# A change to a kernel

A Trainium2 kernel in raw Bass. Each change is traced through the code before it is run; then its result is given, and at the end why.

## The inputs

From the reference program:

~~~python
kernel_name = 'mk_decoder_postln_d2_seqx_r8_b56b14'
~~~

The reference program's inputs, by name, type and shape:

~~~text
x: float32 [4, 512, 128]
ctx_1024: float32 [4, 77, 128]
mask_BxSxS2_bf0: bool [4, 512, 77]
mask_Bx1xSxS2_ik1: int32 [4, 1, 512, 77]
L0_attn_in_proj_weight: float32 [384, 128]
L0_attn_in_proj_bias: float32 [384]
L0_attn_rel_pos_keys: float32 [33, 128]
L0_attn_out_w: float32 [128, 128]
L0_attn_out_b: float32 [128]
L0_xattn_Wq: float32 [128, 128]
L0_xattn_Wk: float32 [128, 128]
L0_xattn_Wv: float32 [128, 128]
L0_xattn_Wo: float32 [128, 128]
L0_ffn_ln_g: float32 [128]
L0_ffn_ln_b: float32 [128]
L0_ffn_bn_g: float32 [128]
L0_ffn_bn_b: float32 [128]
L0_ffn_bn_mean: float32 [128]
L0_ffn_bn_var: float32 [128]
L0_ffn_Wr: float32 [128, 8]
L0_ffn_br: float32 [8]
L0_ffn_W_down: float32 [8, 128, 64]
L0_ffn_b_down: float32 [8, 64]
L0_ffn_W_up: float32 [8, 64, 128]
L0_ffn_b_up: float32 [8, 128]
L1_attn_Wq: float32 [128, 128]
L1_attn_bq: float32 [128]
L1_attn_Wk: float32 [128, 128]
L1_attn_bk: float32 [128]
L1_attn_Wv: float32 [128, 128]
L1_attn_bv: float32 [128]
L1_attn_Wproj: float32 [16, 128]
L1_attn_log_bandwidth: float32 [16]
L1_xattn_WQ_w: float32 [128, 128]
L1_xattn_WQ_b: float32 [128]
L1_xattn_WK_w: float32 [128, 128]
L1_xattn_WK_b: float32 [128]
L1_xattn_WV_w: float32 [128, 128]
L1_xattn_WV_b: float32 [128]
L1_xattn_WO_w: float32 [128, 128]
L1_xattn_WO_b: float32 [128]
L1_ffn_ln1_w: float32 [2, 128]
L1_ffn_ln1_b: float32 [2, 128]
L1_ffn_ln2_w: float32 [2, 128]
L1_ffn_ln2_b: float32 [2, 128]
L1_ffn_wq: float32 [2, 128, 128]
L1_ffn_wk: float32 [2, 128, 128]
L1_ffn_wv: float32 [2, 128, 128]
L1_ffn_wo: float32 [2, 128, 128]
L1_ffn_bq: float32 [2, 128]
L1_ffn_bk: float32 [2, 128]
L1_ffn_bv: float32 [2, 128]
L1_ffn_bo: float32 [2, 128]
L1_ffn_gate_w: float32 [2, 128, 8]
L1_ffn_gate_b: float32 [2, 8]
L1_ffn_e_w1: float32 [2, 8, 128, 512]
L1_ffn_e_b1: float32 [2, 8, 512]
L1_ffn_e_w2: float32 [2, 8, 512, 128]
L1_ffn_e_b2: float32 [2, 8, 128]
~~~

## The kernel

This version passes the check below. Parts that the changes do not touch are left out, as marked.

~~~python
from contextlib import ExitStack
import numpy as np
import concourse.bass as bass
from concourse import mybir
F32 = mybir.dt.float32
BF16 = mybir.dt.bfloat16
I32 = mybir.dt.int32
U8 = mybir.dt.uint8
ALU = mybir.AluOpType
ACT = mybir.ActivationFunctionType
AX = mybir.AxisListType.X
B, S, D = 4, 512, 128
H, HD = 16, 8
T = S // 128
K2 = 77
E = 8
DFF = 512
# ... lines 18 to 20 left out
SCALE = float(HD) ** -0.5
# ... lines 22 to 25 left out
KP = HD * len(PAIRS)
MROW = 64
KM = MROW + 3
GROUP = 4
VW = 2 * GROUP * HD
G = H // GROUP
W = {n: i for i, n in enumerate(
    ["a_q", "a_k", "a_v", "a_o", "x0_q", "x0_k", "x0_v", "x0_o", "b_q", "b_k", "b_v",
     "x1_q", "x1_k", "x1_v", "x1_o", "s0_q", "s0_k", "s0_v", "s0_o", "s1_q", "s1_k", "s1_v", "s1_o"])}
C = {n: i for i, n in enumerate(
    ["a_q", "a_k", "ln_g", "ln_b", "bn_g", "bn_b", "bn_mean", "bn_var", "b_q", "b_k", "x1_q", "x1_k",
     "s0_g", "s0_b", "s0_q", "s0_k", "m0_g", "m0_b", "s1_g", "s1_b", "s1_q", "s1_k", "m1_g", "m1_b"])}
R = {n: i for i, n in enumerate(
    ["a_v", "a_o", "b_v", "x1_v", "x1_o", "s0_v", "s0_o", "s1_v", "s1_o"])}
# ... lines 40 to 42 left out
PER_GROUP = len(KEY_BANKS) // G
RING = 4
SLOTS = 8
TURN_AT = (6, 12, 23)
CROSS_BANKS = G * T
CROSS_TURN_AT = (1, 5, 9)
OUT_FROM = 11
SPREAD_BANKS = (0, 1, 5)
COPIES = [(0, 3, (0, 0)), (3, 2, (1, 0)), (5, 1, (2, 0))]
STACKED = 16 * len(COPIES)
# ... lines 53 to 59 stand in the diff
    "s": {"att": G, "q_split": 3, "q_parked": PARKED, "k_split": 3, "k_parked": PARKED,
          **{f"{what}_stacked{half}": STACKED for what in "qk" for half in range(2)},
          "tok_scores": G * len(MAX_BANKS), "maxed": G * len(MAX_BANKS), **{f"mstacked{g}": 16 for g in range(G)}, "mparts": G,
          "mturned": G, "mrows": G, "key_scores": len(KEY_BANKS), "probs": len(KEY_BANKS), "pv": len(KEY_BANKS)},
    "m": {"up": E * NB, "hid": E * NB, "down": E + 1, "acc": E + 1},
}
def build(nc, A, out):
    with ExitStack() as ctx:
        def sb(name, shape, dt=F32):
# ... lines 69 to 72 left out
        def sem(name):
            if name not in named:
                named[name] = phase.enter_context(nc.semaphore(name))
            return named[name]
        def after(p, name, count):
            return sem(f"{p[0]}_{name}"), count + (FIRST_LAYER[p[0]].get(name, 1) if p[1] == "1" else 0)
# ... lines 79 to 85 left out
        general = ctx.enter_context(nc.psum_tensor("general", [128, 2, 512], F32))
        scores = ctx.enter_context(nc.psum_tensor("scores", [128, 2, 1536], F32))
        def bank(i):
            return scores[:, i // 3, (i % 3) * 512:(i % 3) * 512 + 512]
        w = sb("w", [128, len(W), 128])
        cols = sb("cols", [128, len(C)])
        rows = sb("rows", [128, len(R), 128])
# ... lines 93 to 95 left out
        bw = sb("bw", [128, 6, H + G])
# ... lines 97 to 100 left out
        blk = sb("blk", [128, H])
        rel = sb("rel", [128, 7, H])
# ... lines 103 to 112 left out
        half = sb("half", [128, T])
# ... lines 114 to 116 left out
        xb = sb("xb", [128, T, 128])
        r = sb("r", [128, T, 128])
        nrm = sb("nrm", [128, T, 128])
# ... lines 120 to 124 left out
        ft = sb("ft", [128, S])
        q32 = sb("q32", [128, S])
        k32 = sb("k32", [128, S])
        qpart = sb("qpart", [128, 3, S], BF16)
        kpart = sb("kpart", [128, 3, S], BF16)
        qs = sb("qs", [128, H, S], BF16)
# ... lines 131 to 137 left out
        recip = sb("recip", [128, S])
        att = sb("att", [128, T, 128])
# ... lines 140 to 155 left out
        sm = sb("sm", [128, T, 4, H])
        smx = sb("smx", [128, T, H])
        zsum = sb("zsum", [128, 4])
        zb = sb("zb", [128, 128])
        lg = sb("lg", [128, 10, T, E])
        lm = sb("lm", [128, 10, T])
        wds = sb("wds", [128, HH])
        bds = sb("bds", [HH, 1])
        wus = sb("wus", [HH + 1, 128])
        hid = sb("hid", [HH + 1, S])
        cwt = k32[0:E, :].rearrange("p (t n) -> p t n", t=T)
        pick = sb("pick", [128, 2], I32)
        zk = sb("zk", [128, T, H])
# ... lines 169 to 179 stand in the diff
        qres = dist[:, 0, 0, :]
        kres = dist[:, 0, 1, :]
        sel = flat[0:96, 0:H * 128].rearrange("p (h n) -> p h n", h=H)
        tri = flat[:, H * 128:(H + 2) * 128].rearrange("p (a n) -> p a n", a=2)
        x1d = nc.dram_tensor("x1_scratch", (B, S, D), F32).ap()
        qd = nc.dram_tensor("q_scratch", (4, 3, HD, H, S), BF16).ap()
        kd = nc.dram_tensor("k_scratch", (2, 3, HD, H, S), BF16).ap()
        ckd = nc.dram_tensor("ck_scratch", (2, 3, HD, H, K2), BF16).ap()
# ... lines 188 to 194 left out
        def col(name):
            return cols[:, C[name]:C[name] + 1]
        def over_tiles(row):
            return row.unsqueeze(1).to_broadcast([128, T, 128])
        with nc.Block() as block:
            n_first = W["a_o"] + 1
            loads = [(ident[:], A["ident"]), (blk[:], A["blk"]), (tri, A["tri"]), (sel, A["sel"]),
                     (relcol[:], A["relcol"]), (bw[:, 0, :], A["bw"]), (cols[:], A["cols"]),
                     (w[:, 0:n_first, :], A["w"][:, 0:n_first, :]), (rows[:], A["rows"])]
            late = [(w[:, n_first:, :], A["w"][:, n_first:, :]), (gates[:], A["gates"]), (gate_rows[:], A["gate_rows"]),
                    (rev[:], A["rev"]), (wproj[:], A["wproj"]), (fold[:], A["fold"]), (wdown[:], A["wdown"]),
                    (bdown[:], A["bdown"]), (wup[:], A["wup"]), (b2[:], A["b2"]), (b1[:], A["b1"]),
                    (w1[:], A["w1"]), (w2[:], A["w2"])]
            @block.sync
            def _(sp):
# ... lines 210 to 214 left out
            def _(pool):
                chain = Chain(pool, "p_pool_chain")
                nc.gpsimd.memset(half[:], -0.5)
# ... lines 218 to 222 left out
                for j in range(GROUP):
                    one = slice(VW // 2 + j * HD, VW // 2 + (j + 1) * HD)
                    chain(nc.gpsimd.memset(cvalues[0:K2, :, j::GROUP, one], 1.0))
                chain(nc.gpsimd.memset(qs[:], 0.0))
                pool.wait_ge(sem("p_loaded"), n_loads)
                chain(nc.gpsimd.tensor_scalar(bnr[:, 0:1], col("bn_var"), EPS, None, ALU.add))
                chain(nc.gpsimd.tensor_tensor(bnr[:, 1:2], bnr[:, 0:1], half[:, 0:1], ALU.pow))
            @block.scalar
            def _(act):
# ... lines 232 to 234 left out
                nc.scalar.activation(bw[:, 2, :], bw[:, 1, :], ACT.Exp).then_inc(sem("p_exp"), 1)
                act.wait_ge(sem("p_exp"), 1)
                nc.scalar.activation(bw[:, 3, :], bw[:, 2, :], ACT.Ln, bias=1.0).then_inc(sem("p_ln"), 1)
            @block.vector
            def _(dve):
# ... lines 240 to 264 left out
        def norm_vector(dve, chain, n, src, dst):
            for t in range(T):
                i = nc.vector.bn_stats(st6[:, t, :], src[:, t, :])
            chain(i)
            for t in range(T):
                i = nc.vector.bn_aggr(mv[:, t, :], st6[:, t, :])
            i.then_inc(sem("ln_stats"), 1)
            dve.wait_ge(sem("ln_rstd"), n + 1)
            for t in range(T):
                i = nc.vector.tensor_scalar(dst[:, t, :], src[:, t, :], mv[:, t, 0:1], rstd[:, t:t + 1],
                                            ALU.subtract, ALU.mult)
            i.then_inc(sem("ln_done"), 1)
            dve.wait_ge(sem("ln_done"), n + 1)
        def norm_pool(pool, chain, n):
            pool.wait_ge(sem("ln_stats"), n + 1)
            chain(nc.gpsimd.tensor_scalar(var[:], mv[:, :, 1], EPS, None, ALU.add))
            nc.gpsimd.tensor_tensor(rstd[:], var[:], half[:], ALU.pow).then_inc(sem("ln_rstd"), 1)
        def turn(dst, src):
            for t in range(T):
                i = nc.tensor.transpose(dst[:, t * 128:(t + 1) * 128], src[:, t, :], ident[:])
            return i
        def project_tokens(dst, feat, weight, n=128):
            for t in range(T):
                i = nc.tensor.matmul(dst[:, t * n:(t + 1) * n], feat[:, t * 128:(t + 1) * 128], weight,
                                     start=True, stop=True)
            return i
        def weight(name):
            return w[:, W[name], :]
        def split(engine, chain, part, res, src, done):
            engine.tensor_copy(part[0], src).then_inc(done(1)[0], 1)
            chain.engine.wait_ge(*done(1))
            chain(engine.tensor_tensor(res, src, part[0], ALU.subtract))
            engine.tensor_copy(part[1], res).then_inc(done(2)[0], 1)
            chain.engine.wait_ge(*done(2))
            engine.tensor_tensor(part[2], res, part[1], ALU.subtract).then_inc(done(3)[0], 1)
        def park(sp, dst, part):
            return sp.dma_start(dst.rearrange("d h n -> h d n"), part)
        def stack_copy(sp, dst, parked, copy, side):
            first, n, part = copy
            src = parked.rearrange("i d h n -> i d (h n)")
            src = src[part[1]:part[1] + n].rearrange("i d m -> (i d) m") if side else \
                src[part[0]:part[0] + 1].to_broadcast([n, HD, src.shape[2]])
            return sp.dma_start(dst[first * HD:(first + n) * HD].rearrange("p h n -> p (h n)"), src)
        def place_values(dst, src, bias, tiles):
            for j in range(GROUP):
                if tiles:
                    o = dst[:, :, j::GROUP, j * HD:(j + 1) * HD]
                    i_ = src.rearrange("p t (g j d) -> p t g j d", j=GROUP, d=HD)[:, :, :, j, :]
                    b_ = bias.rearrange("p (g j d) -> p g j d", j=GROUP, d=HD)[:, :, j, :].unsqueeze(1)\
                        .to_broadcast([128, T, G, HD])
                else:
                    o = dst[:, j::GROUP, j * HD:(j + 1) * HD]
                    i_ = src.rearrange("p (g j d) -> p g j d", j=GROUP, d=HD)[:, :, j, :]
                    b_ = bias and bias[0].rearrange("p (g j d) -> p g j d", j=GROUP, d=HD)[:, :, j, :]
                i = nc.vector.tensor_copy(o, i_) if b_ is None else nc.vector.tensor_tensor(o, i_, b_, ALU.add)
# ... lines 320 to 416 stand in the diff
        nc.all_engine_barrier()
        def context_sync(sp, b):
            sp.dma_start(x[:], x1d[bass.ds(b, 1), :, :].rearrange("a (t p) n -> p (a t) n", p=128))\
                .then_inc(sem("x_loaded"), 16)
            sp.dma_start(cx[:], A["ctx"][bass.ds(b, 1), :, :].rearrange("a k n -> (a k) n"))\
                .then_inc(sem("cx_loaded"), 16)
            for dst, src in ((mask0, "mask0"), (mask1, "mask1")):
                sp.dma_start(dst[:], A[src][bass.ds(b, 1), :, :].rearrange("a (t p) k -> p (a t) k", p=128))\
                    .then_inc(sem("masks_loaded"), 16)
            for dst, src in ((mask0t, "mask0t"), (mask1t, "mask1t")):
                sp.dma_start(dst[:], A[src][bass.ds(b, 1), :, :].rearrange("a k s -> (a k) s"))\
# ... lines 428 to 432 left out
        def context_stack(sp, j):
            sp.wait_ge(sem(f"ck_parked{j}"), PARKED)
            for copy in COPIES:
                stack_copy(sp, cks[:, j], ckd[j], copy, 1).then_inc(sem(f"ck_stacked{j}"), 16)
        def context_tensor(pe):
# ... lines 438 to 440 left out
            for j in range(2):
                nc.tensor.matmul(bank(1 + j)[:, 0:K2], weight(f"x{j}_k"), cxt[:], start=True, stop=True)\
                    .then_inc(sem("ck"), 1)
            for j in range(2):
                nc.tensor.matmul(bank(3 + j)[0:K2, 0:128], cxt[:], weight(f"x{j}_v"), start=True, stop=True)\
                    .then_inc(sem("cv"), 1)
        def context_scalar(act):
            act.wait_ge(sem("cx_turned"), 1)
            nc.scalar.activation(cxt[:], bank(0)[:, 0:K2], ACT.Copy).then_inc(sem("cxt"), 1)
            act.wait_ge(sem("ck"), 1)
            nc.scalar.activation(ck32[:, 0, :], bank(1)[:, 0:K2], ACT.Copy).then_inc(sem("ck32"), 1)
            act.wait_ge(sem("ck"), 2)
            nc.scalar.activation(ck32[:, 1, :], bank(2)[:, 0:K2], ACT.Identity, bias=col("x1_k"))\
                .then_inc(sem("ck32"), 1)
        def context_pool(pool, chain):
# ... lines 456 to 460 left out
            nc.gpsimd.tensor_scalar(cbias[:, 0, :, :], mask0[:], -BIG, None, ALU.mult)
            nc.gpsimd.tensor_scalar(cbiast[:], mask0t[:], -BIG, None, ALU.mult)
            nc.gpsimd.tensor_scalar(cbias[:, 1, :, :], mask1[:], 0.0, -BIG, ALU.is_equal, ALU.mult)
            nc.gpsimd.tensor_scalar(opent[:], mask1t[:], 0.0, 0.5, ALU.is_equal, ALU.is_lt)
            nc.gpsimd.tensor_scalar(shut[:], mask1[:], 0.0, None, ALU.is_equal).then_inc(sem("masks_ready"), 1)
        def context_vector(dve, chain):
            dve.wait_ge(sem("cv"), 2)
            place_values(cvalues[0:K2, 0], bank(3)[0:K2, 0:128], None, False)
            place_values(cvalues[0:K2, 1], bank(4)[0:K2, 0:128], [rows[0:K2, R["x1_v"], :]], False)\
                .then_inc(sem("cvalues"), 1)
        def shut_vector(dve, chain):
            dve.wait_ge(sem("masks_ready"), 1)
            chain(nc.vector.tensor_reduce(anyshut[:], shut[:], AX, ALU.max))
            chain(nc.vector.tensor_scalar(anyshut[:], anyshut[:], -1.0, BIG, ALU.add, ALU.mult))
        def park_sync(sp, p, what, scratch, part):
# ... lines 476 to 487 stand in the diff
                .then_inc(sem(f"{p[0]}_mstacked{g}"), 16)
        def max_turned(g):
            return general[:, 1, :] if g < G - 1 else bank(4)
        def max_split_vector(dve, chain, p, g=0, heads=H):
            a = slice(g * heads, (g + 1) * heads)
            part = mparts[:].rearrange("p t i h -> p t (i h)")[:, :, 0:3 * heads]\
                .rearrange("p t (i h) -> p t i h", i=3)
            chain(nc.vector.tensor_copy(part[:, :, 0, :], negmax[:, :, a]))
            chain(nc.vector.tensor_tensor(mres[:, :, a], negmax[:, :, a], part[:, :, 0, :], ALU.subtract))
            chain(nc.vector.tensor_copy(part[:, :, 1, :], mres[:, :, a]))
            nc.vector.tensor_tensor(part[:, :, 2, :], mres[:, :, a], part[:, :, 1, :], ALU.subtract)\
                .then_inc(sem(f"{p[0]}_mparts"), 1)
        def max_turn_tensor(pe, p, dst, g=0, heads=H):
            pe.wait_ge(*after(p, "mparts", g + 1))
            for t in range(T):
                i = nc.tensor.matmul(dst[0:3 * heads, t * 128:(t + 1) * 128],
                                     mparts[:].rearrange("p t i h -> p t (i h)")[:, t, 0:3 * heads], identb[:],
                                     start=True, stop=True)
            i.then_inc(sem(f"{p[0]}_mturned"), 1)
        def max_rows_vector(dve, p, src, g=0, heads=H):
# ... lines 508 to 510 left out
            nc.vector.tensor_copy(mrows[0:3 * heads, g % 2, :], src[0:3 * heads, :]).then_inc(sem(f"{p[0]}_mrows"), 1)
# ... lines 512 to 514 left out
        def reciprocals(chain, side, tile=None):
            at = slice(0, S) if tile is None else slice(tile * 128, (tile + 1) * 128)
            chain(nc.vector.reciprocal(recip[:, at], general[:, side, at]))
        def attention_out(dve, chain, p, side, inverted=False):
            if side:
                dve.wait_ge(*after(p, "att", 2))
            if not inverted:
                reciprocals(chain, side)
            for g in (2 * side, 2 * side + 1):
                val, at = out_rows(g)
                nc.vector.tensor_tensor(ft[g * VW // 2:(g + 1) * VW // 2, :], val, recip[at:at + VW // 2, :], ALU.mult)\
                    .then_inc(sem(f"{p[0]}_att"), 1)
        def finish_tensor(pe, p, wo):
            pe.wait_ge(*after(p, "att", G))
            project_tokens(bank(1), ft, weight(wo)).then_inc(sem(f"{p[0]}_y"), 1)
        def cross_tensor(pe, j, ready, count):
            p = f"x{j}"
            pe.wait_ge(sem(ready), count)
            turn(general[:, 0, :], x).then_inc(sem(f"{p[0]}_turned"), 1)
            pe.wait_ge(*after(p, "ft", 1))
            nc.tensor.matmul(general[:, 1, :], weight(f"{p}_q"), ft[:], start=True, stop=True)\
                .then_inc(sem(f"{p[0]}_q"), 1)
            pe.wait_ge(sem("masks_ready"), 1)
            if j == 0:
# ... lines 539 to 545 stand in the diff
                    pe.wait_ge(*after(p, "maxed", n - 1))
                o = bank(4 + n % 2)
                nc.tensor.matmul(o[:, 0:GROUP * K2].rearrange("p (h k) -> p h k", k=K2), identb[:],
                                 cbias[:, j, t, :].unsqueeze(1).to_broadcast([128, GROUP, K2]),
                                 start=True, stop=False)
                for i in range(GROUP):
                    h = g * GROUP + i
                    last = nc.tensor.matmul(o[:, i * K2:(i + 1) * K2], qs[0:MROW, h, t * 128:(t + 1) * 128],
                                            cks[0:MROW, j, h, :], start=False, stop=(i == GROUP - 1))
                last.then_inc(sem("x_tok_scores"), 1)
            def turn_bank(g):
                if g == G - 1:
# ... lines 558 to 561 left out
            def key_scores(h):
# ... lines 563 to 565 left out
                if j == 0:
# ... lines 567 to 569 left out
                    nc.tensor.matmul(o, cks[:, j, h, :], qs[:, h, :], start=False, stop=True)\
                        .then_inc(sem("x_key_scores"), 1)
                else:
                    nc.tensor.matmul(o, cks[0:MROW, j, h, :], qs[0:MROW, h, :], start=True, stop=False,
                                     skip_group_check=True).then_inc(sem("x1_raw"), 1)
            def less_maximum(h):
# ... lines 576 to 578 left out
                nc.tensor.matmul(bank(h % RING)[0:K2, :], cks[MROW:128, j, h, :], qs[MROW:128, h, :],
                                 start=False, stop=True, skip_group_check=True)\
                    .then_inc(sem("x_key_scores"), 1)
            def weighted_values(h):
                pe.wait_ge(*after(p, "probs", h + 1))
                at = (h // GROUP % 2) * VW
                nc.tensor.matmul(general[at:at + VW, h // GROUP // 2, :], cvalues[:, j, h, :],
                                 probs[:, h % SLOTS, :], start=(h % GROUP == 0), stop=(h % GROUP == GROUP - 1))\
                    .then_inc(sem("x_pv"), 1)
            for n in range(T):
                max_bank(n)
# ... lines 590 to 595 stand in the diff
                if 2 * T + h < CROSS_BANKS:
                    max_bank(2 * T + h)
                if h < H:
                    key_scores(h)
                if j == 1 and 1 <= h <= H:
                    less_maximum(h - 1)
                if h >= 3:
                    weighted_values(h - 3)
            finish_tensor(pe, p, f"{p}_o")
        def cross_pool(pool, j):
            pool.wait_ge(*((sem("ln_done"), 4) if j else (sem("masks_ready"), 1)))
# ... lines 607 to 609 left out
        def cross_scalar(act, j):
            p = f"x{j}"
            act.wait_ge(*after(p, "turned", 1))
            nc.scalar.activation(ft[:], general[:, 0, :], ACT.Copy).then_inc(sem(f"{p[0]}_ft"), 1)
            act.wait_ge(*after(p, "q", 1))
            nc.scalar.activation(q32[:], general[:, 1, :], ACT.Identity, bias=(sc[:, 0:1] if j else 0.0), scale=SCALE)\
                .then_inc(sem(f"{p[0]}_q32"), 1)
            act.wait_ge(*after(p, "probs_set", 1))
            for h in range(H):
# ... lines 619 to 621 left out
                nc.scalar.activation(probs[0:K2, h % SLOTS, :], bank(h % RING)[0:K2, :], ACT.Exp)\
                    .then_inc(sem("x_probs"), 1)
        def cross_vector(dve, chain, j, n):
            p = f"x{j}"
            dve.wait_ge(*after(p, "q32", 1))
            split(nc.vector, chain, [qpart[:, i, :] for i in range(3)], qres, q32[:],
                  lambda n: after(p, "q_split", n))
            def reduce_bank(n):
                g, t = n // T, n % T
                dve.wait_ge(*after(p, "tok_scores", n + 1))
                nc.vector.tensor_reduce(rmax[:, t, g * GROUP:(g + 1) * GROUP],
                                        bank(4 + n % 2)[:, 0:GROUP * K2].rearrange("p (h k) -> p h k", k=K2),
                                        AX, ALU.max).then_inc(sem("x_maxed"), 1)
            def parts(g):
                dve.wait_ge(*after(p, "maxed", T * (g + 1)))
                a = slice(g * GROUP, (g + 1) * GROUP)
                if j == 1:
                    chain(nc.vector.tensor_tensor(rmax[:, :, a], rmax[:, :, a],
                                                  anyshut[:].unsqueeze(2).to_broadcast([128, T, GROUP]), ALU.max))
                chain(nc.vector.tensor_scalar(negmax[:, :, a], rmax[:, :, a], -BIG / 10, -1.0, ALU.max, ALU.mult))
# ... lines 642 to 648 left out
            for h in range(H):
# ... lines 650 to 654 left out
                if j == 1:
                    dve.wait_ge(sem("x1_raw"), h + 1)
                    o = bank(h % RING)[0:K2, :]
                    nc.vector.scalar_tensor_tensor(out=o, in0=o, scalar=-1e-9, in1=opent[:], op0=ALU.add,
                                                   op1=ALU.mult).then_inc(sem("x1_masked"), 1)
# ... lines 660 to 668 left out
            if j == 1:
                dve.wait_ge(*after(p, "xb", 1))
            chain(nc.vector.tensor_tensor(r[:], tok(bank(1)), (xb if j else x)[:], ALU.add))
            norm_vector(dve, chain, n, r, x)
        def ffn0_tensor(pe, n):
            pe.wait_ge(sem("ln_done"), n)
            turn(general[:, 0, :], nrm).then_inc(sem("f_turned"), 1)
# ... lines 676 to 679 left out
            nc.tensor.matmul(bank(2)[0:HH, :], wds[:], ft[:], start=True, stop=True).then_inc(sem("f_down"), 1)
# ... lines 681 to 686 left out
        def ffn0_scalar(act):
# ... lines 688 to 691 left out
            nc.scalar.activation(lg[:, 1, 0, :], lg[:, 1, 0, :], ACT.Exp).then_inc(sem("f_exp"), 1)
            act.wait_ge(sem("f_picked"), 1)
            act.wait_ge(sem("f_down"), 1)
            nc.scalar.activation(hid[0:HH, :], bank(2)[0:HH, :], ACT.Relu, bias=bds[:, 0:1]).then_inc(sem("f_hid"), 1)
# ... lines 696 to 702 left out
        def ffn0_vector(dve, chain, n):
# ... lines 704 to 708 left out
            nc.vector.tensor_copy(zb[:], zsum[:, 3:4].to_broadcast([128, 128])).then_inc(sem("f_zb"), 1)
# ... lines 710 to 740 left out
        def bump_tensor(pe, n):
            pe.wait_ge(sem("ln_done"), n)
            turn(general[:, 0, :], x).then_inc(sem("b_turned"), 1)
            pe.wait_ge(sem("b_ft"), 1)
            nc.tensor.matmul(general[:, 1, :], weight("b_k"), ft[:], start=True, stop=True).then_inc(sem("b_k"), 1)
            nc.tensor.matmul(bank(0), weight("b_q"), ft[:], start=True, stop=True).then_inc(sem("b_q"), 1)
            project_tokens(bank(1), ft, weight("b_v")).then_inc(sem("b_v"), 1)
            pe.wait_ge(sem("b_q32"), 1)
            nc.tensor.matmul(bank(2)[0:H, :], wproj[:], q32[:], start=True, stop=True).then_inc(sem("b_zq"), 1)
            pe.wait_ge(sem("b_k32"), 1)
            project_tokens(bank(3), k32, wproj[:], H).then_inc(sem("b_zk"), 1)
# ... lines 752 to 779 left out
            to_tokens(G - 1).then_inc(sem("b_y"), 1)
        def bump_scalar(act):
            act.wait_ge(sem("b_turned"), 1)
            nc.scalar.activation(ft[:], general[:, 0, :], ACT.Copy).then_inc(sem("b_ft"), 1)
            act.wait_ge(sem("b_k"), 1)
            nc.scalar.activation(k32[:], general[:, 1, :], ACT.Identity, bias=col("b_k")).then_inc(sem("b_k32"), 1)
            act.wait_ge(sem("b_q"), 1)
            nc.scalar.activation(q32[:], bank(0), ACT.Identity, bias=col("b_q")).then_inc(sem("b_q32"), 1)
# ... lines 788 to 792 left out
            for h in range(H):
# ... lines 794 to 796 left out
                for kb in range(T):
                    i = nc.scalar.activation(dist[:, h % 2, kb, :], bank(SPREAD_BANKS[h % len(SPREAD_BANKS)]), ACT.Abs,
                                             bias=zk[:, kb, h:h + 1])
# ... lines 800 to 803 left out
        def bump_vector(dve, chain, n):
            dve.wait_ge(sem("b_v"), 1)
            place_values(values, tok(bank(1)), rows[:, R["b_v"], :], True).then_inc(sem("b_vb"), 1)
# ... lines 807 to 815 left out
            nc.vector.tensor_scalar(zk[:], bank(3)[:, 0:T * H].rearrange("p (t h) -> p t h", t=T), -1.0, None,
                                    ALU.mult).then_inc(sem("b_zk_ready"), 1)
            for h in range(H):
# ... lines 819 to 821 left out
                nc.vector.tensor_scalar(hat[:, h % 2, :, :], dist[:, h % 2, :, :], bw[:, 1, h:h + 1],
                                        bw[:, 1, h:h + 1], ALU.min, ALU.subtract).then_inc(sem("b_hat"), 1)
# ... lines 824 to 826 left out
        def self_tensor(pe, l, n):
            p = f"s{l}"
            pe.wait_ge(sem("ln_done"), n)
            turn(general[:, 0, :], nrm).then_inc(sem(f"{p[0]}_turned"), 1)
            pe.wait_ge(*after(p, "ft", 1))
            nc.tensor.matmul(general[:, 1, :], weight(f"{p}_q"), ft[:], start=True, stop=True)\
                .then_inc(sem(f"{p[0]}_q"), 1)
            nc.tensor.matmul(bank(0), weight(f"{p}_k"), ft[:], start=True, stop=True).then_inc(sem(f"{p[0]}_k"), 1)
            project_tokens(bank(1), ft, weight(f"{p}_v")).then_inc(sem(f"{p[0]}_v"), 1)
            def half_stacked(half):
                for what in "qk":
                    pe.wait_ge(*after(p, f"{what}_stacked{half}", STACKED))
# ... lines 839 to 853 left out
            def turn_bank(g):
                if g == G - 1:
                    pe.wait_ge(*after(p, "maxed", G * len(MAX_BANKS)))
# ... lines 857 to 898 left out
        def self_scalar(act, l):
# ... lines 900 to 907 left out
            nc.scalar.activation(k32[:], bank(0), ACT.Identity, bias=col(f"{p}_k")).then_inc(sem(f"{p[0]}_k32"), 1)
            for u in range(len(KEY_BANKS)):
# ... lines 910 to 912 left out
                nc.scalar.activation(probs[:, u % SLOTS, :], bank(u % RING), ACT.Exp).then_inc(sem("s_probs"), 1)
        def self_vector(dve, chain, l, n):
            p = f"s{l}"
            norm_vector(dve, chain, n, x, nrm)
            dve.wait_ge(*after(p, "q32", 1))
            split(nc.vector, chain, [qpart[:, i, :] for i in range(3)], qres, q32[:],
                  lambda n: after(p, "q_split", n))
            dve.wait_ge(*after(p, "k32", 1))
# ... lines 921 to 923 left out
            place_values(values, tok(bank(1)), rows[:, R[f"{p}_v"], :], True).then_inc(sem("s_values"), 1)
            def reduce_bank(n):
# ... lines 926 to 928 left out
                nc.vector.tensor_reduce(rmax[:, t, g * GROUP + h0:g * GROUP + h0 + nh],
                                        bank(4 + n % 2)[:, 0:nh * kl].rearrange("p (h k) -> p h k", k=kl),
                                        AX, ALU.max).then_inc(sem("s_maxed"), 1)
# ... lines 932 to 936 left out
            def outputs(side):
                dve.wait_ge(*after(p, "pv", 2 * PER_GROUP * (side + 1)))
# ... lines 939 to 950 left out
            dve.wait_ge(*after(p, "xb", 1))
            chain(nc.vector.tensor_tensor(x[:], tok(bank(1)), xb[:], ALU.add))
        def moe_tensor(pe, l, n):
            p = f"m{l}"
            pe.wait_ge(sem("ln_done"), n)
            turn(general[:, 0, :], nrm).then_inc(sem(f"{p[0]}_turned"), 1)
            pe.wait_ge(*after(p, "ft", 1))
# ... lines 958 to 1003 left out
        def moe_scalar(act, l):
# ... lines 1005 to 1013 left out
            nc.scalar.activation(lm[:, 5, :], lm[:, 4, :], ACT.Exp).then_inc(sem(f"{p[0]}_exp"), 1)
            for e in range(2 if l else E):
                if e >= 2:
                    act.wait_ge(*after(p, "down", e if e > 2 else 1))
                for c in range(NB):
                    k = e * NB + c
                    act.wait_ge(*after(p, "up", k + 1))
                    nc.scalar.activation(hb[:, e % 2, c, :], bank(k % 6), ACT.Gelu,
                                         bias=chosen[:, e, 2 * DFF + c:2 * DFF + c + 1] if l else b1[:, e, c:c + 1]).then_inc(sem(f"{p[0]}_hid"), 1)
        def moe_vector(dve, chain, l, n):
            p = f"m{l}"
            norm_vector(dve, chain, n, x, nrm)
            if l:
                dve.wait_ge(*after(p, "ft", 1))
                chain(nc.vector.tensor_scalar(zsum[:, 1:2], zsum[:, 0:1], 1.0 / S, None, ALU.mult))
                nc.vector.tensor_copy(zb[:], zsum[:, 1:2].to_broadcast([128, 128])).then_inc(sem("m1_zb"), 1)
            dve.wait_ge(*after(p, "logits", 1))
            shape = [128, T, E]
            chain(nc.vector.tensor_tensor(lg[:, 0, :, :], general[:, 1, 0:T * E].rearrange("p (t e) -> p t e", t=T),
                                          gate_rows[:, 1 + l, :].unsqueeze(1).to_broadcast(shape), ALU.add))
            first_best(chain, lg[:, 1, :, :], lg[:, 0, :, :], lm[:, 0, :], lg[:, 2, :, :], lm[:, 1, :])
            chain(nc.vector.scalar_tensor_tensor(out=lg[:, 3, :, :], in0=lg[:, 1, :, :], scalar=-BIG,
                                                 in1=lg[:, 0, :, :], op0=ALU.mult, op1=ALU.add))
            first_best(chain, lg[:, 4, :, :], lg[:, 3, :, :], lm[:, 2, :], lg[:, 2, :, :], lm[:, 3, :])
            nc.vector.tensor_tensor(lm[:, 4, :], lm[:, 2, :], lm[:, 0, :], ALU.subtract).then_inc(sem(f"{p[0]}_gap"), 1)
            if l:
                for j in range(2):
                    i = nc.vector.tensor_scalar(pick[:, j:j + 1], lm[:, 1 + 2 * j, 0:1], -1.0, float(E),
                                                ALU.mult, ALU.add)
                i.then_inc(sem("m1_pick"), 1)
            dve.wait_ge(*after(p, "exp", 1))
            chain(nc.vector.tensor_scalar(lm[:, 6, :], lm[:, 5, :], 1.0, None, ALU.add))
            chain(nc.vector.reciprocal(lm[:, 7, :], lm[:, 6, :]))
            chain(nc.vector.tensor_tensor(lm[:, 8, :], lm[:, 5, :], lm[:, 7, :], ALU.mult))
            nc.vector.tensor_tensor(lg[:, 6, :, :], lg[:, 1, :, :], lm[:, 7, :].unsqueeze(2).to_broadcast(shape), ALU.mult)
            chain(nc.vector.tensor_tensor(lg[:, 7, :, :], lg[:, 4, :, :], lm[:, 8, :].unsqueeze(2).to_broadcast(shape),
                                          ALU.mult))
            nc.vector.tensor_tensor(lg[:, 8, :, :], lg[:, 6, :, :], lg[:, 7, :, :], ALU.add).then_inc(sem(f"{p[0]}_cw"), 1)
            def expert(e, o):
                dve.wait_ge(*after(p, "down", o + 1))
                for t in range(T):
                    cw = lm[:, 7 + e, t:t + 1] if l else lg[:, 8, t, e:e + 1]
                    i = nc.vector.scalar_tensor_tensor(out=x[:, t, :], in0=general[:, o % 2, t * 128:(t + 1) * 128],
                                                       scalar=cw, in1=x[:, t, :], op0=ALU.mult, op1=ALU.add)
# ... lines 1058 to 1065 left out
            nc.vector.tensor_tensor(x[:], tok(general[:, 1, :]), x[:], ALU.add).then_inc(sem(f"{p[0]}_acc"), 1)
# ... lines 1067 to 1069 left out
        def moe_pick_sync(sp):
            sp.wait_ge(sem("m1_pick"), 1)
            for j in range(2):
                e = sp.value_load(pick[0:1, j:j + 1], min_val=0, max_val=E - 1)
                sp.dma_start(chosen[:, j, :], A["chosen"][:, bass.ds(e, 1), :].rearrange("p a n -> p (a n)"))\
                    .then_inc(sem(f"m1_picked{j}"), 16)
        with nc.Fori(0, B) as b:
            with nc.Block() as block:
                @block.sync
                def _(sp):
                    context_sync(sp, b)
# ... lines 1081 to 1093 stand in the diff
                        p = f"s{l}"
                        park_sync(sp, p, "q", qd[2 + l], qpart)
                        park_sync(sp, p, "k", kd[l], kpart)
                        for half in range(2):
                            stack_sync(sp, p, "q", qd[2 + l], qs, 0, half)
                            stack_sync(sp, p, "k", kd[l], ks, 1, half)
                        for g in range(G):
                            max_sync(sp, p, g, GROUP)
                    moe_pick_sync(sp)
                    sp.wait_ge(sem("ln_done"), 10)
                    sp.dma_start(out[bass.ds(b, 1), :, :].rearrange("a (t p) n -> p (a t) n", p=128), nrm[:])\
# ... lines 1105 to 1107 left out
                def _(pe):
# ... lines 1109 to 1112 left out
                    cross_tensor(pe, 1, "ln_done", 4)
# ... lines 1114 to 1118 left out
                def _(act):
# ... lines 1120 to 1129 left out
                def _(pool):
# ... lines 1131 to 1133 left out
                    for n in range(4):
                        norm_pool(pool, chain, n)
                    def with_bias(name, ready, p):
                        pool.wait_ge(sem("ln_done"), ready)
                        nc.gpsimd.tensor_tensor(xb[:], x[:], over_tiles(rows[:, R[name], :]), ALU.add)\
                            .then_inc(sem(f"{p[0]}_xb"), 1)
                    with_bias("x1_o", 4, "x1")
                    pool.wait_ge(*after("x1", "xb", 1))
                    cross_pool(pool, 1)
                    norm_pool(pool, chain, 4)
                    pool.wait_ge(sem("ln_done"), 5)
# ... lines 1145 to 1151 left out
                def _(dve):
# ... lines 1153 to 1169 left out
def lay_out(i):
# ... lines 1171 to 1187 left out
    rows = [ipb[2 * D:], i["L0_attn_out_b"], i["L1_attn_bv"], i["L1_xattn_WV_b"], i["L1_xattn_WO_b"]]
# ... lines 1189 to 1238 left out
~~~

## The check

Each version is built for the chip and then run in the instruction-level simulator with its race detector on. The run must end, and the outputs must be finite and agree with the reference within bounds. A version can fail by a data race, a semaphore race, a deadlock, NaN or inf, wrong values, a read of memory that it has not written, or a refusal by the build. The simulator fills memory that was never written with NaN and refuses most reads of bytes that still belong to an earlier tile.

## Change 1, to the kernel above

~~~diff
--- before.py
+++ after.py
@@ -53,7 +53,8 @@
 HALVES = (slice(0, H // 2), slice(H // 2, H))
 PARKED = 16 * 3
 FIRST_LAYER = {
-    "x": {"att": G, "xb": 0, "q_split": 3, "q_parked": PARKED, "q_stacked": STACKED,
+    "x": {"att": G, "xb": 0, "q_split": 3, "q_parked": PARKED,
+          **{f"q_stacked{half}": STACKED for half in range(2)},
           "tok_scores": CROSS_BANKS, "maxed": CROSS_BANKS, **{f"mstacked{g}": 16 for g in range(G)},
           "mparts": G, "mturned": G, "mrows": G, "key_scores": H,
           "probs": H, "pv": H},
@@ -169,11 +170,9 @@
         zres = sb("zres", [H, S])
         zmid = sb("zmid", [H, S], BF16)
         zpart = sb("zpart", [96, S], BF16)
-        vb = nrm
         dist = sb("dist", [128, 2, T, S])
         hat = sb("hat", [128, 2, T, S])
         hb = dist
-        prod = hat[:, 0]
         flat = hat[:].rearrange("p a t s -> p (a t s)")
         probs = flat.rearrange("p (r n) -> p r n", r=SLOTS)
         chosen = flat[:, 0:2 * CHOSEN].rearrange("p (e n) -> p e n", e=2)
@@ -320,97 +319,127 @@
             return i
         def tok(bank_ap):
             return bank_ap.rearrange("p (t n) -> p t n", t=T)
-        with nc.Fori(0, T) as chunk:
+        def spare(n):
+            return dist[:, n // T, n % T, :]
+        def tiles(ap):
+            return ap.rearrange("p (t n) -> p t n", t=T)
+        ax, axb, ar, anrm, aatt = ([b[:], tiles(spare(n))] for n, b in enumerate((x, xb, r, nrm, att)))
+        aq, ak, aft = ([b[:], spare(5 + n)] for n, b in enumerate((q32, k32, ft)))
+        asm = [sm[:], recip[:, 0:T * 4 * H].rearrange("p (t s h) -> p t s h", t=T, s=4)]
+        asmx = [smx[:], recip[:, T * 4 * H:T * 5 * H].rearrange("p (t h) -> p t h", t=T)]
+        aprod = [hat[:, 0], hat[:, 1]]
+        a_turn, a_query, a_key = [general[:, 0, :], bank(2)], [general[:, 1, :], bank(4)], [bank(0), bank(5)]
+        a_score = [bank(n)[:, 0:T * 4 * H] for n in (3, 1)]
+        with nc.Fori(0, T // 2) as turns:
             with nc.Block() as block:
                 @block.sync
                 def _(sp):
-                    sp.dma_start(x[:], A["x"][:, bass.ds(chunk * 128, 128), :].rearrange("t p n -> p t n"))\
-                        .then_inc(sem("a_x"), 16)
-                    sp.wait_ge(sem("ln_done"), 1)
-                    sp.dma_start(x1d[:, bass.ds(chunk * 128, 128), :].rearrange("t p n -> p t n"), nrm[:])\
-                        .then_inc(sem("a_stored"), 16)
-                    sp.wait_ge(sem("a_stored"), 16)
+                    for u in range(2):
+                        sp.dma_start(ax[u], A["x"][:, bass.ds(turns * 256 + u * 128, 128), :].rearrange("t p n -> p t n"))\
+                            .then_inc(sem(f"a_x{u}"), 16)
+                    for u in range(2):
+                        sp.wait_ge(sem("ln_done"), u + 1)
+                        sp.dma_start(x1d[:, bass.ds(turns * 256 + u * 128, 128), :].rearrange("t p n -> p t n"), anrm[u])\
+                            .then_inc(sem("a_stored"), 16)
+                    sp.wait_ge(sem("a_stored"), 32)
                 @block.tensor
                 def _(pe):
-                    pe.wait_ge(sem("a_x"), 16)
-                    turn(general[:, 0, :], x).then_inc(sem("a_turned"), 1)
-                    pe.wait_ge(sem("a_ft"), 1)
-                    nc.tensor.matmul(general[:, 1, :], weight("a_q"), ft[:], start=True, stop=True)\
-                        .then_inc(sem("a_q"), 1)
-                    nc.tensor.matmul(bank(0), weight("a_k"), ft[:], start=True, stop=True).then_inc(sem("a_k"), 1)
-                    project_tokens(bank(1), ft, weight("a_v")).then_inc(sem("a_v"), 1)
-                    pe.wait_ge(sem("a_qt"), 1)
-                    sc4 = bank(3)[:, 0:T * 4 * H].rearrange("p (t s h) -> p t s h", t=T, s=4)
-                    for t in range(T):
-                        pe.wait_ge(sem("a_prod"), t + 1)
-                        nc.tensor.matmul(bank(3)[:, t * 4 * H:(t + 1) * 4 * H], q32[:, t * 128:(t + 1) * 128],
-                                         rel[:, 3 - t:7 - t, :].rearrange("p s h -> p (s h)"),
-                                         start=True, stop=False)
-                        for s in range(4):
-                            i = nc.tensor.matmul(sc4[:, t, s, :], prod[:, t, s * 128:(s + 1) * 128], blk[:],
-                                                 start=False, stop=(s == 3))
-                    i.then_inc(sem("a_scores"), 1)
-                    pe.wait_ge(sem("a_att"), 1)
-                    turn(general[:, 0, :], att).then_inc(sem("a_att_turned"), 1)
-                    pe.wait_ge(sem("a_att_ft"), 1)
-                    project_tokens(general[:, 1, :], ft, weight("a_o")).then_inc(sem("a_y"), 1)
+                    for u in range(2):
+                        pe.wait_ge(sem(f"a_x{u}"), 16)
+                        turn(a_turn[u], ax[u]).then_inc(sem(f"a_turned{u}"), 1)
+                    for u in range(2):
+                        pe.wait_ge(sem(f"a_ft{u}"), 1)
+                        nc.tensor.matmul(a_query[u], weight("a_q"), aft[u], start=True, stop=True)\
+                            .then_inc(sem(f"a_q{u}"), 1)
+                        nc.tensor.matmul(a_key[u], weight("a_k"), aft[u], start=True, stop=True)\
+                            .then_inc(sem(f"a_k{u}"), 1)
+                        project_tokens(a_turn[u], aft[u], weight("a_v")).then_inc(sem(f"a_v{u}"), 1)
+                    for u in range(2):
+                        pe.wait_ge(sem(f"a_qt{u}"), 1)
+                        sc4 = a_score[u].rearrange("p (t s h) -> p t s h", t=T, s=4)
+                        for t in range(T):
+                            pe.wait_ge(sem(f"a_prod{u}"), t + 1)
+                            nc.tensor.matmul(a_score[u][:, t * 4 * H:(t + 1) * 4 * H], aq[u][:, t * 128:(t + 1) * 128],
+                                             rel[:, 3 - t:7 - t, :].rearrange("p s h -> p (s h)"),
+                                             start=True, stop=False)
+                            for s in range(4):
+                                i = nc.tensor.matmul(sc4[:, t, s, :], aprod[u][:, t, s * 128:(s + 1) * 128], blk[:],
+                                                     start=False, stop=(s == 3))
+                        i.then_inc(sem(f"a_scores{u}"), 1)
+                    for u in range(2):
+                        pe.wait_ge(sem(f"a_att{u}"), 1)
+                        turn(a_turn[u], aatt[u]).then_inc(sem(f"a_att_turned{u}"), 1)
+                        pe.wait_ge(sem(f"a_att_ft{u}"), 1)
+                        project_tokens(a_query[u], aft[u], weight("a_o")).then_inc(sem(f"a_y{u}"), 1)
                 @block.scalar
                 def _(act):
-                    act.wait_ge(sem("a_turned"), 1)
-                    nc.scalar.activation(ft[:], general[:, 0, :], ACT.Copy).then_inc(sem("a_ft"), 1)
-                    act.wait_ge(sem("a_q"), 1)
-                    nc.scalar.activation(q32[:], general[:, 1, :], ACT.Identity, bias=col("a_q"))\
-                        .then_inc(sem("a_qt"), 1)
-                    act.wait_ge(sem("a_k"), 1)
-                    nc.scalar.activation(k32[:], bank(0), ACT.Identity, bias=col("a_k")).then_inc(sem("a_kt"), 1)
-                    act.wait_ge(sem("a_centred"), 1)
-                    nc.scalar.activation(sm[:], sm[:], ACT.Exp, scale=SCALE).then_inc(sem("a_exp"), 1)
-                    act.wait_ge(sem("a_att_turned"), 1)
-                    nc.scalar.activation(ft[:], general[:, 0, :], ACT.Copy).then_inc(sem("a_att_ft"), 1)
+                    for u in range(2):
+                        act.wait_ge(sem(f"a_turned{u}"), 1)
+                        nc.scalar.activation(aft[u], a_turn[u], ACT.Copy).then_inc(sem(f"a_ft{u}"), 1)
+                    for u in range(2):
+                        act.wait_ge(sem(f"a_q{u}"), 1)
+                        nc.scalar.activation(aq[u], a_query[u], ACT.Identity, bias=col("a_q"))\
+                            .then_inc(sem(f"a_qt{u}"), 1)
+                        act.wait_ge(sem(f"a_k{u}"), 1)
+                        nc.scalar.activation(ak[u], a_key[u], ACT.Identity, bias=col("a_k"))\
+                            .then_inc(sem(f"a_kt{u}"), 1)
+                    for u in range(2):
+                        act.wait_ge(sem(f"a_centred{u}"), 1)
+                        nc.scalar.activation(asm[u], asm[u], ACT.Exp, scale=SCALE).then_inc(sem(f"a_exp{u}"), 1)
+                    for u in range(2):
+                        act.wait_ge(sem(f"a_att_turned{u}"), 1)
+                        nc.scalar.activation(aft[u], a_turn[u], ACT.Copy).then_inc(sem(f"a_att_ft{u}"), 1)
                 @block.gpsimd
                 def _(pool):
                     chain = Chain(pool, "pool_chain")
-                    pool.wait_ge(sem("a_x"), 16)
-                    nc.gpsimd.tensor_tensor(xb[:], x[:], over_tiles(rows[:, R["a_o"], :]), ALU.add)\
-                        .then_inc(sem("a_xb"), 1)
-                    norm_pool(pool, chain, 0)
+                    for u in range(2):
+                        pool.wait_ge(sem(f"a_x{u}"), 16)
+                        nc.gpsimd.tensor_tensor(axb[u], ax[u], over_tiles(rows[:, R["a_o"], :]), ALU.add)\
+                            .then_inc(sem(f"a_xb{u}"), 1)
+                        pool.wait_ge(sem(f"a_xb{u}"), 1)
+                    for u in range(2):
+                        norm_pool(pool, chain, u)
                 @block.vector
                 def _(dve):
                     chain = Chain(dve, "dve_chain")
-                    dve.wait_ge(sem("a_v"), 1)
-                    nc.vector.tensor_tensor(vb[:], tok(bank(1)), over_tiles(rows[:, R["a_v"], :]), ALU.add)
-                    dve.wait_ge(sem("a_qt"), 1)
-                    dve.wait_ge(sem("a_kt"), 1)
-                    for t in range(T):
-                        nc.vector.tensor_tensor(
-                            tok(prod[:, t, :]), tok(k32[:]),
-                            q32[:, t * 128:(t + 1) * 128].unsqueeze(1).to_broadcast([128, 4, 128]),
-                            ALU.mult).then_inc(sem("a_prod"), 1)
-                    dve.wait_ge(sem("a_scores"), 1)
-                    sc4 = bank(3)[:, 0:T * 4 * H].rearrange("p (t s h) -> p t s h", t=T, s=4)
-                    chain(nc.vector.tensor_reduce(smx[:], sc4.rearrange("p t s h -> p t h s"), AX, ALU.max))
-                    nc.vector.tensor_tensor(sm[:], sc4, smx[:].unsqueeze(2).to_broadcast([128, T, 4, H]),
-                                            ALU.subtract).then_inc(sem("a_centred"), 1)
-                    dve.wait_ge(sem("a_exp"), 1)
-                    chain(nc.vector.tensor_reduce(smx[:], sm[:].rearrange("p t s h -> p t h s"), AX, ALU.add))
-                    chain(nc.vector.reciprocal(smx[:], smx[:]))
-                    chain(nc.vector.tensor_tensor(sm[:], sm[:], smx[:].unsqueeze(2).to_broadcast([128, T, 4, H]),
-                                                  ALU.mult))
-                    for t in range(T):
-                        i = nc.vector.tensor_tensor(
-                            prod[:, t, :].rearrange("p (a d) -> p a d", d=HD),
-                            vb[:].rearrange("p s (h d) -> p (s h) d", d=HD),
-                            sm[:, t, :, :].rearrange("p s h -> p (s h)").unsqueeze(2).to_broadcast([128, 4 * H, HD]),
-                            ALU.mult)
-                    chain(i)
-                    for t in range(T):
-                        i = nc.vector.tensor_reduce(att[:, t, :], prod[:, t, :].rearrange("p (s n) -> p n s", s=4),
-                                                    AX, ALU.add)
-                    i.then_inc(sem("a_att"), 1)
-                    dve.wait_ge(sem("a_y"), 1)
-                    dve.wait_ge(sem("a_xb"), 1)
-                    chain(nc.vector.tensor_tensor(r[:], tok(general[:, 1, :]), xb[:], ALU.add))
-                    norm_vector(dve, chain, 0, r, nrm)
+                    for u in range(2):
+                        dve.wait_ge(sem(f"a_v{u}"), 1)
+                        nc.vector.tensor_tensor(anrm[u], tok(a_turn[u]), over_tiles(rows[:, R["a_v"], :]), ALU.add)
+                        dve.wait_ge(sem(f"a_qt{u}"), 1)
+                        dve.wait_ge(sem(f"a_kt{u}"), 1)
+                        for t in range(T):
+                            nc.vector.tensor_tensor(
+                                tok(aprod[u][:, t, :]), tok(ak[u]),
+                                aq[u][:, t * 128:(t + 1) * 128].unsqueeze(1).to_broadcast([128, 4, 128]),
+                                ALU.mult).then_inc(sem(f"a_prod{u}"), 1)
+                    for u in range(2):
+                        dve.wait_ge(sem(f"a_scores{u}"), 1)
+                        sc4 = a_score[u].rearrange("p (t s h) -> p t s h", t=T, s=4)
+                        chain(nc.vector.tensor_reduce(asmx[u], sc4.rearrange("p t s h -> p t h s"), AX, ALU.max))
+                        nc.vector.tensor_tensor(asm[u], sc4, asmx[u].unsqueeze(2).to_broadcast([128, T, 4, H]),
+                                                ALU.subtract).then_inc(sem(f"a_centred{u}"), 1)
+                    for u in range(2):
+                        dve.wait_ge(sem(f"a_exp{u}"), 1)
+                        chain(nc.vector.tensor_reduce(asmx[u], asm[u].rearrange("p t s h -> p t h s"), AX, ALU.add))
+                        chain(nc.vector.reciprocal(asmx[u], asmx[u]))
+                        chain(nc.vector.tensor_tensor(asm[u], asm[u], asmx[u].unsqueeze(2).to_broadcast([128, T, 4, H]),
+                                                      ALU.mult))
+                        for t in range(T):
+                            i = nc.vector.tensor_tensor(
+                                aprod[u][:, t, :].rearrange("p (a d) -> p a d", d=HD),
+                                anrm[u].rearrange("p s (h d) -> p (s h) d", d=HD),
+                                asm[u][:, t, :, :].rearrange("p s h -> p (s h)").unsqueeze(2)
+                                .to_broadcast([128, 4 * H, HD]), ALU.mult)
+                        chain(i)
+                        for t in range(T):
+                            i = nc.vector.tensor_reduce(aatt[u][:, t, :],
+                                                        aprod[u][:, t, :].rearrange("p (s n) -> p n s", s=4), AX, ALU.add)
+                        i.then_inc(sem(f"a_att{u}"), 1)
+                    for u in range(2):
+                        dve.wait_ge(sem(f"a_y{u}"), 1)
+                        dve.wait_ge(sem(f"a_xb{u}"), 1)
+                        chain(nc.vector.tensor_tensor(ar[u], tok(a_query[u]), axb[u], ALU.add))
+                        norm_vector(dve, chain, u, ar[u], anrm[u])
             clear_semaphores()
         end_phase()
         nc.sync.wait_ge(late_loaded, n_late)
@@ -476,12 +505,11 @@
             for i in range(3):
                 sp.wait_ge(*after(p, f"{what}_split", i + 1))
                 park(sp, scratch[i], part[:, i, :]).then_inc(sem(f"{p[0]}_{what}_parked"), 16)
-        def stack_sync(sp, p, what, scratch, stack, side, half=None):
+        def stack_sync(sp, p, what, scratch, stack, side, half):
             sp.wait_ge(*after(p, f"{what}_parked", PARKED))
-            heads = slice(0, H) if half is None else HALVES[half]
             for copy in COPIES:
-                stack_copy(sp, stack[:, heads], scratch[:, :, heads], copy, side)\
-                    .then_inc(sem(f"{p[0]}_{what}_stacked{'' if half is None else half}"), 16)
+                stack_copy(sp, stack[:, HALVES[half]], scratch[:, :, HALVES[half]], copy, side)\
+                    .then_inc(sem(f"{p[0]}_{what}_stacked{half}"), 16)
         def max_sync(sp, p, g=0, heads=H):
             sp.wait_ge(*after(p, "mrows", g + 1))
             sp.dma_start(qs[MROW:KM, g * heads:(g + 1) * heads, :], mrows[0:3 * heads, g % 2, :])\
@@ -539,7 +567,7 @@
                 pe.wait_ge(sem("cvalues"), 1)
                 pe.wait_ge(sem("ck32"), 2)
             pe.wait_ge(sem(f"ck_stacked{j}"), STACKED)
-            pe.wait_ge(*after(p, "q_stacked", STACKED))
+            pe.wait_ge(*after(p, "q_stacked0", STACKED))
             def max_bank(n):
                 g, t = n // T, n % T
                 if n >= 2:
@@ -590,6 +618,7 @@
             turn_bank(0)
             for n in range(T, 2 * T):
                 max_bank(n)
+            pe.wait_ge(*after(p, "q_stacked1", STACKED))
             for h in range(H + 3):
                 if h in CROSS_TURN_AT:
                     turn_bank(CROSS_TURN_AT.index(h) + 1)
@@ -1081,13 +1110,15 @@
                     context_park(sp, 0)
                     park_sync(sp, "x0", "q", qd[0], qpart)
                     context_stack(sp, 0)
-                    stack_sync(sp, "x0", "q", qd[0], qs, 0)
+                    for half in range(2):
+                        stack_sync(sp, "x0", "q", qd[0], qs, 0, half)
                     for g in range(G):
                         max_sync(sp, "x0", g, GROUP)
                     context_park(sp, 1)
                     context_stack(sp, 1)
                     park_sync(sp, "x1", "q", qd[1], qpart)
-                    stack_sync(sp, "x1", "q", qd[1], qs, 0)
+                    for half in range(2):
+                        stack_sync(sp, "x1", "q", qd[1], qs, 0, half)
                     for g in range(G):
                         max_sync(sp, "x1", g, GROUP)
                     for l in range(2):
~~~

### Trace

1. Hunks in order.
   - FIRST_LAYER["x"]: `q_stacked` becomes `q_stacked0` and `q_stacked1`, each STACKED = 16*3 = 48.
   - Aliases: `vb` and `prod` are removed.
   - Phase a: the four-trip loop becomes two trips of two chunks. The second chunk uses `dist` slices, `recip`, `hat[:, 1]` and other PSUM banks, with per-chunk semaphores `a_*0` and `a_*1`. `a_stored` is shared.
   - `stack_sync`: `half` becomes mandatory.
   - `cross_tensor`: it waits on `q_stacked0` first and on `q_stacked1` before the head loop.
   - Sync block: two stack calls for each of x0 and x1.

2. Do the new aliases overlap? `spare(n)` is `dist[:, n//4, n%4, :]`, 512 fp32. Chunk 1 of x, xb, r, nrm, att takes n = 0..4, and q32, k32, ft take 5..7, so all eight slices are distinct and `dist` is exactly full. `asm[1]` is recip columns 0:256 and `asmx[1]` is 256:320, inside 512. `aprod` takes hat[:, 0] and hat[:, 1]. SBUF does not grow.

3. Does anything live sit in those bytes? `sel` is flat 0:2048, which is hat[:, 0] and was already overwritten. `tri` is flat 2048:2304, which is the start of hat[:, 1] and is newly overwritten. The printed body of phase a never reads `tri`, and `probs` covers flat 0:4096 in the batch loop, so `tri` cannot be needed there. Its consumers in the load block are left out, but they sit in an earlier block. The late loads are still in flight during phase a. Could one target `dist`, `hat` or `recip`? They load constants used on every batch trip, while the batch loop overwrites those three buffers each trip (`qres`, `probs`, `reciprocals`), so an alias there could not have survived.

4. PSUM. Chunk 0 uses general 0, general 1, bank 0 and bank 3; chunk 1 uses banks 2, 4, 5 and 1. That makes eight distinct banks. Within a chunk, `project_tokens(a_turn[u], ...)` overwrites the transposed x that ACT reads, and PE has passed `a_ft{u}`. The later `turn(a_turn[u], aatt[u])` follows `a_att{u}`, which DVE raises after reading the V projection. The output projection into `a_query[u]` follows ACT's read, since PE waited on `a_qt{u}` earlier. The key bank is written once per trip.

5. Score accumulation: for each t, one `start=True` matmul covers 64 columns, then four `start=False` matmuls fall inside those columns. The next t clears the bank's written bits, but the previous t's sums are finished and its data stays, as the Trainium skill's PSUM page says that only bits are cleared. Chunk 1 does not begin in bank 1 until chunk 0's are all issued, and it is another bank anyway.

6. DVE, first loop. `anrm[u]` is written with no increment. Its reader is the product after `a_exp{u}`. That wait depends on `a_centred{u}`, on `a_scores{u}` and on `a_prod{u}` reaching 4, all raised by DVE instructions after the write in the strict FIFO queue. This gives a semaphore path for both chunks. Counts: four increments per `a_prod{u}`, and PE waits 1, 2, 3, 4.

7. Is `aprod[u]` rewritten while PE reads it? The rewrite follows `a_exp{u}`, which follows `a_scores{u}`, attached to the last matmul of that chunk; matmuls complete in program order. The rewrite is chained before the reduce. `asmx[u]` is read by the subtract that raises `a_centred{u}` and is rewritten only after `a_exp{u}`.

8. ACT's second write of `aft[u]` follows `a_att_turned{u}`, a PE instruction later than the three projections reading it. PE rereads it after `a_att_ft{u}`.

9. Deadlock in phase a? PE's order is turns 0,1; projections 0,1; scores 0,1; then att0, y0, att1, y1. ACT and DVE walk u in that same order in each stage. DVE produces att0 and att1 before waiting on y0, and neither needs y0. Pool raises xb0 and xb1 needing only the loads, then waits on `ln_stats`. No cycle.

10. Shared norm buffers `st6`, `mv`, `var`, `rstd`, run with n = 0 then 1. DVE waits `ln_done` 1 before chunk 1's bn_stats, so mv and rstd have been read. Pool writes `var` again after `ln_stats` 2, which lies behind DVE's wait on `ln_rstd` 1, raised by the pow that read var. Pool's next write of `rstd` also follows `ln_stats` 2. The counts are ln_stats 2, ln_rstd 2, ln_done 2, and they restart after `clear_semaphores()`.

11. DMAs. Loads use separate `a_x0` and `a_x1`, each awaited at 16. Two stores share `a_stored`: can a partial sum satisfy a wait? The only wait is 32, the full total, so no. SP stores `anrm[0]` after ln_done 1, and nothing rewrites it in that trip. Rows: turns 0 gives 0..127 and 128..255, turns 1 gives 256..383 and 384..511. All of x1d is written.

12. The operands are legal: the Pool adds read SBUF only, DVE adds take one PSUM tensor, and matmul outputs fill at most one bank. Views such as `anrm[1].rearrange("p s (h d) -> p (s h) d")` merge strides 128 and 8*16, which is contiguous. Phase a has roughly forty semaphores. The batch phase gains one; its total is not printable from the shown lines.

13. Cross stacking. Each half issues three DMAs, +48 on `x_q_stacked{half}`. In x0 PE waits 48 on each; in x1 `after` gives 48+48 = 96, matching the two x layers. x1's increments need x1's `q_split`, which follows x0's end, where PE had already passed both 48 waits. No mixed increments.

14. Are heads read before their half lands? `max_bank(0..3)` is g = 0, heads 0..3; `max_bank(4..7)` is g = 1, heads 4..7. All lie in half 0. The elided body of `turn_bank` turns maxima by its printed callee, reading `mparts`. The first head ≥ 8 is in `max_bank(8)` at h = 0, after the new `q_stacked1` wait. `key_scores` also starts after it.

15. SP order: both halves wait only on `q_parked`, then `max_sync` waits on `mrows`. PE needs half 1 only after half 0's work, and half 1 is issued without depending on PE. No cycle. Half 1's DMA writes heads 8..15 while PE reads heads 0..7, and `max_sync` writes rows 64..66 against rows 0..47; the bytes are disjoint. x1's stacks overwrite qs only after x0's readers ended. A remaining waiter on the old `x_q_stacked` would have to be in unchanged elided lines; none is visible.

16. Weighing. No fault was found. The riskiest new access is the write of `aprod[1]` over hat[:, 1], once for products and again for weighted values; `i.then_inc(sem(f"a_scores{u}"), 1)`, carried through `a_exp{u}`, closes the reuse, and `tri` has no printed reader there. The half-1 reads are closed by the `q_stacked1` wait placed before the head loop. The forecast is that the version passes, with a small residue for left-out lines.

Verdict before the run: it passes the check (chance of passing: 90 in 100).

### Result

The version passed the check.

## Why change 1 passed

A near version failed with a data race:

~~~text
PsumBankConflict: PSUM bank conflict (core 0): DVE READ(scores) and the earlier PE WRITE(scores) both use PSUM bank 5, partitions 0-31, and nothing orders them: the earlier instruction is PE instruction #49 and engine DVE is only synchronized with PE instructions through #40.
Prior Instruction I-281 :  PE Matmult out=[dt.float32@scores_set+1888:[[3072, 128], [1, 16]]] in=[dt.float32@sb_blk_set:[[16, 128], [1, 16]], dt.float32@sb_hat_set+2816:[[4096, 128], [1, 128]]] start_tensor_calc=False stop_tensor_calc=False tile_size=(128, 128) tile_position=(0, 0) 
[cut]
~~~

From that version to this one:

~~~diff
--- before.py
+++ after.py
@@ -330,5 +330,5 @@
         aprod = [hat[:, 0], hat[:, 1]]
         a_turn, a_query, a_key = [general[:, 0, :], bank(2)], [general[:, 1, :], bank(4)], [bank(0), bank(5)]
-        a_score = [bank(3)[:, u * T * 4 * H:(u + 1) * T * 4 * H] for u in range(2)]
+        a_score = [bank(n)[:, 0:T * 4 * H] for n in (3, 1)]
         with nc.Fori(0, T // 2) as turns:
             with nc.Block() as block:
~~~

The easiest place to break is the score stage. After `a_scores0`, DVE starts `tensor_reduce` and the subtract on chunk 0's scores, while PE goes straight on to chunk 1's score matmuls. PE's waits there, `a_qt1` and `a_prod1`, do not follow those DVE reads. No semaphore orders the two, so the banks must differ. `a_score = [bank(n)[:, 0:T * 4 * H] for n in (3, 1)]` provides that. Bank 1 has no other user among the printed phase-a lines.

The near version put both chunks in `bank(3)`, at columns 0:256 and 256:512. Its message fits exactly. PE issues 8 transposes, 12 projection matmuls and 20 score matmuls, so chunk 0 ends at #40, the point DVE is synchronized through. #49 is chunk 1, t = 1, s = 2. Offset 1888 is 1536 + 352, column 352 of `bank(3)`, and hat offset 2816 is `aprod[1]` at 768. The DVE read is cut off; it is likely chunk 0's maximum or subtract.

Disjoint columns do not help. The rule, stated by the Trainium skill's PSUM page and by the message, is that two engines on one bank and quadrant need ordering. Bank 5 in the message is likely `bank(3)` counted after the two banks of `general`.

The trace in hindsight. The forecast was right. Step 4 decided it with "eight distinct banks", and step 5 added "it is another bank anyway". Neither set chunk 0's DVE reads of the scores against chunk 1's PE writes, the unordered overlap that failed the near version, and step 16 ranked `hat[:, 1]` as riskiest instead.

Step 6 is false in "all raised by DVE instructions": `a_scores{u}` is raised by PE's last score matmul. The path still holds, because PE waits on `a_prod{u}` before that matmul, and DVE raises `a_prod{u}` after the write of `anrm[u]`.

Step 15 is false in "half 1 is issued without depending on PE": its `q_parked` wait leads through `q_split` and `q32` to PE's query matmul. That matmul precedes PE's stack waits, so there is still no cycle.

Step 3 on `tri`'s consumers and on the late loads, and steps 14 and 15 on `turn_bank` and old waiters, rested on left-out lines. The pass settles those doubts for the simulator, together with the semaphore total. A chip run is not run.

To carry over. When a stage is split into two interleaved chunks, list for each PSUM bank what one engine reads for chunk 0 while PE writes chunk 1; without a wait between them they need different banks (or quadrants), not merely different columns.
